# A change to a kernel

A Trainium2 kernel in raw Bass. Each change is traced through the code before it is run; then its result is given, and at the end why.

## The inputs

The reference program's inputs, by name, type and shape:

~~~text
r_dense: float32 [2048, 13]
r_sparse_idx: int32 [2048, 26]
L0_rec_emb_tables: float32 [26, 12500, 64]
L0_rec_dw1: float32 [13, 64]
L0_rec_db1: float32 [64]
L0_rec_dw2: float32 [64, 64]
L0_rec_db2: float32 [64]
L0_rec_ow1: float32 [2079, 512]
L0_rec_ob1: float32 [512]
L0_rec_ow2: float32 [512, 256]
L0_rec_ob2: float32 [256]
L0_rec_ow3: float32 [256, 128]
L0_rec_ob3: float32 [128]
L0_rec_ow4: float32 [128, 1]
L0_rec_ob4: float32 [1]
~~~

## The kernel

This version passes the check below.

~~~python
from contextlib import ExitStack
import numpy as np
import concourse.bass as bass
from concourse import mybir
F32 = mybir.dt.float32
I32 = mybir.dt.int32
U32 = mybir.dt.uint32
ALU = mybir.AluOpType
ACT = mybir.ActivationFunctionType
P = 128
GROUPS = [(0, 4), (4, 8), (8, 12), (12, 13)]
BATCHES = [(0, 4), (4, 8), (8, 12), (12, 14), (14, 16)]
def kernel_body(
    nc: bass.Bass,
    dense_t: bass.AP,
    idx: bass.AP,
    first: bass.AP,
    table: bass.AP,
    dw1: bass.AP,
    dw2: bass.AP,
    ow1: bass.AP,
    ow1_pairs: bass.AP,
    ow2: bass.AP,
    ow3: bass.AP,
    ow4: bass.AP,
    biases: bass.AP,
    ident: bass.AP,
    out: bass.AP,
    V: int,
):
    ND, B = dense_t.shape
    D = dw1.shape[1]
    H1, H2, H3 = ow1.shape[1], ow2.shape[1], ow3.shape[1]
    TILES = B // P
    NF = idx.shape[2]
    NP = NF // 2
    SLOTS = NF + 1
    NDELTA = (SLOTS - 1) // 2
    NPAIR = SLOTS * NDELTA
    QUAD = 32
    PC = 3
    PR = ow1_pairs.shape[0] // PC
    M1, M2 = H1 // P, H2 // P
    CHUNK = 512
    RING = 4
    NG = len(GROUPS)
    N = max(b - a for a, b in BATCHES) * P
    SETS = P // QUAD
    HALF = QUAD // 2
    GCOLS = SETS * SLOTS
    assert PR * PC >= NPAIR + 1 and PR <= P and 2 * D == P and H3 == P and H1 == CHUNK and GROUPS[-1][1] == NP
    assert TILES == BATCHES[-1][1] == 16
    with ExitStack() as ctx:
        def sb(name, shape, dt=F32):
            return ctx.enter_context(nc.sbuf_tensor(name, shape, dt))
        def psum(name, shape):
            return ctx.enter_context(nc.psum_tensor(name, shape, F32))
        def sem(name):
            return ctx.enter_context(nc.semaphore(name))
        tr_ps = psum("tr_ps", [P, 2, CHUNK])
        gram_ps = psum("gram_ps", [P, SETS, CHUNK])
        l1_ps = [psum(f"l1_ps{i}", [P, CHUNK]) for i in range(2)]
        first_sb = sb("first_sb", [P, 2, NF], I32)
        idx_raw = sb("idx_raw", [P, TILES, NF], I32)
        wrap = sb("wrap", [P, TILES, NF])
        idx_f = sb("idx_f", [P, TILES, NF])
        rows = sb("rows", [P, TILES, NF], U32)
        emb = sb("emb", [P, RING, NP, 2 * D])
        feat = [sb(f"feat{i}", [P, NP, P]) for i in range(2)]
        slots = [sb(f"slots{i}", [P, HALF, SETS, QUAD]) for i in range(2)]
        gram_c = sb("gram_c", [P, QUAD, SLOTS])
        gram_b = [sb(f"gram_b{i}", [P, SLOTS + NDELTA, QUAD]) for i in range(2)]
        pairs_b = [sb(f"pairs_b{i}", [P, PC * PR]) for i in range(2)]
        pairs = [sb(f"pairs{i}", [PR, PC, P]) for i in range(2)]
        dense_sb = sb("dense_sb", [ND, B])
        dense_h = sb("dense_h", [D, B])
        dense_e = sb("dense_e", [D, B])
        dw1_sb = sb("dw1_sb", [ND, D])
        dw2_sb = sb("dw2_sb", [D, D])
        w1_sb = sb("w1_sb", [P, NP, H1])
        w1d_sb = sb("w1d_sb", [D, H1])
        w1p_sb = sb("w1p_sb", [PR, PC, H1])
        w2_sb = sb("w2_sb", [P, M1, H2])
        w3_sb = sb("w3_sb", [P, M2, H3])
        w4_sb = sb("w4_sb", [P, 1])
        bias_sb = sb("bias_sb", [P, 6])
        ident_sb = sb("ident_sb", [P, P])
        h1 = [sb(f"h1_{i}", [P, H1]) for i in range(2)]
        h1t = [sb(f"h1t{i}", [P, M1, N]) for i in range(2)]
        h2 = sb("h2", [P, M2, N])
        h3 = sb("h3", [P, N])
        y = sb("y", [1, B])
        OB2, OB3, DB1, DB2, OB4 = 0, M2, M2 + 1, M2 + 2, M2 + 3
        first_in = sem("first_in")
        idx_in = sem("idx_in")
        dense_w_in = sem("dense_w_in")
        ident_in = sem("ident_in")
        w1_in = [sem(f"w1_in{n}") for n in range(NG)]
        w1x_in = sem("w1x_in")
        w234_in = sem("w234_in")
        gathered = [[sem(f"gathered{r}_{n}") for n in range(NG)] for r in range(RING)]
        out_stored = sem("out_stored")
        idx_step = sem("idx_step")
        rows_in = sem("rows_in")
        consts_in = sem("consts_in")
        dense1_done = sem("dense1_done")
        dense2_done = sem("dense2_done")
        dense_h_ready = sem("dense_h_ready")
        dense_e_ready = sem("dense_e_ready")
        transposed = sem("transposed")
        feat_act = sem("feat_act")
        feat_dve = sem("feat_dve")
        dense_slot = sem("dense_slot")
        slots_act = sem("slots_act")
        slots_dve = sem("slots_dve")
        gram_done = sem("gram_done")
        gram_act = sem("gram_act")
        gram_dve = sem("gram_dve")
        gram_turned = sem("gram_turned")
        gram_ext = sem("gram_ext")
        pairs_picked = sem("pairs_picked")
        pairs_turned = sem("pairs_turned")
        pairs_in = sem("pairs_in")
        l1_done = sem("l1_done")
        h1_ready = sem("h1_ready")
        h1_turned = sem("h1_turned")
        h1t_ready = sem("h1t_ready")
        l2_done = sem("l2_done")
        l3_done = sem("l3_done")
        l4_done = sem("l4_done")
        upper_out = sem("upper_out")
        w1_dram = ow1[D:D + NP * P, :].rearrange("(k p) n -> p k n", p=P)
        block = ctx.enter_context(nc.Block())
        LOOP = TILES - 2
        def stage(t):
            b, s = divmod(t - 5, 4)
            return (b, s) if b >= 0 else (None, None)
        def upper_cols(b):
            return (BATCHES[b][1] - BATCHES[b][0]) * P
        @block.sync
        def _(sp):
            sp.dma_start(first_sb[:], first).then_inc(first_in, 16)
            sp.dma_start(ident_sb[:], ident).then_inc(ident_in, 16)
            for n, (a, b) in enumerate(GROUPS):
                sp.dma_start(w1_sb[:, a:b, :], w1_dram[:, a:b, :]).then_inc(w1_in[n], 16)
            sp.dma_start(w1d_sb[:], ow1[0:D, :]).then_inc(w1x_in, 16)
            sp.dma_start(w1p_sb[:], ow1_pairs.rearrange("(c r) n -> r c n", r=PR)).then_inc(w1x_in, 16)
            sp.dma_start(w2_sb[:], ow2.rearrange("(k p) n -> p k n", p=P)).then_inc(w234_in, 16)
            sp.dma_start(w3_sb[:], ow3.rearrange("(k p) n -> p k n", p=P)).then_inc(w234_in, 16)
            sp.dma_start(w4_sb[:], ow4).then_inc(w234_in, 16)
            for b, (a, e) in enumerate(BATCHES):
                sp.wait_ge(upper_out, 4 * b + 4)
                sp.dma_start(out[a * P:e * P, :].rearrange("b o -> o b"), y[:, a * P:e * P]).then_inc(out_stored, 16)
            sp.wait_ge(out_stored, 16 * len(BATCHES))
        @block.gpsimd
        def _(pool):
            for t in range(TILES):
                pool.wait_ge(rows_in, min(t, 1) + 1)
                if t >= 1:
                    pool.wait_ge(transposed, (t - 1) * NG + 1)
                for n, (a, b) in enumerate(GROUPS):
                    for c in range(2 * a, 2 * b):
                        pool.indirect_dma_start(
                            out=emb[:, t % RING, c // 2, c % 2 * D:(c % 2 + 1) * D], out_offset=None, in_=table,
                            in_offset=bass.IndirectOffsetOnAxis(ap=rows[:, t, c:c + 1], axis=0),
                        ).then_inc(gathered[t % RING][n], 16)
        @block.vector
        def _(dve):
            step = 0
            for a, b in ((0, 1), (1, TILES)):
                if a == 0:
                    dve.wait_ge(first_in, 16)
                    r = first_sb[:, 1:2, :]
                else:
                    dve.wait_ge(idx_in, 16)
                    r = idx_raw[:, a:b, :]
                w, f = wrap[:, a:b, :], idx_f[:, a:b, :]
                base = first_sb[:, 0:1, :].to_broadcast([P, b - a, NF])
                nc.vector.tensor_scalar(w, r, 0.0, float(V), ALU.is_lt, ALU.mult).then_inc(idx_step, 1)
                dve.wait_ge(idx_step, step + 1)
                nc.vector.scalar_tensor_tensor(out=f, in0=r, scalar=float(-V), in1=w,
                                               op0=ALU.max, op1=ALU.add).then_inc(idx_step, 1)
                dve.wait_ge(idx_step, step + 2)
                nc.vector.scalar_tensor_tensor(out=rows[:, a:b, :], in0=f, scalar=float(V - 1), in1=base,
                                               op0=ALU.min, op1=ALU.add).then_inc(rows_in, 1)
                step += 2
            for i in range(2):
                nc.vector.memset(slots[i][:, :, :, SLOTS:QUAD], 0.0).then_inc(consts_in, 1)
                nc.vector.memset(pairs_b[i][:, NPAIR:NPAIR + 1], 1.0).then_inc(consts_in, 1)
                nc.vector.memset(pairs_b[i][:, NPAIR + 1:PC * PR], 0.0).then_inc(consts_in, 1)
            dve.wait_ge(dense_w_in, 4 * 16)
            def evac_features(t, n):
                a, b = GROUPS[n]
                src = tr_ps[:, n % 2, 0:(b - a) * P].rearrange("p (k c) -> p k c", c=P)
                dve.wait_ge(transposed, t * NG + n + 1)
                nc.vector.tensor_copy(feat[t % 2][:, a:b, :], src).then_inc(feat_dve, 1)
            def odd_slots(t):
                dve.wait_ge(feat_act, 2 * t + 2)
                dve.wait_ge(feat_dve, 2 * t + 2)
                for h in range(2):
                    src = feat[t % 2][D:P].rearrange("p k (c h j) -> p h j c k", h=2, j=HALF)[:, h]
                    last = nc.vector.tensor_copy(slots[t % 2][h * D:(h + 1) * D, :, :, NP:2 * NP], src)
                last.then_inc(slots_dve, 1)
            def pairs_copy(t):
                dve.wait_ge(pairs_turned, t + 1)
                nc.vector.tensor_copy(pairs[t % 2][:], tr_ps[0:PR, 0, 0:PC * P].rearrange(
                    "p (c b) -> p c b", b=P)).then_inc(pairs_in, 1)
            def hidden1_turn(t):
                dve.wait_ge(h1_turned, t + 1)
                b = sum(t >= e for _, e in BATCHES)
                c = (t - BATCHES[b][0]) * P
                nc.vector.tensor_copy(h1t[b % 2][:, :, c:c + P],
                                      l1_ps[t % 2][:].rearrange("p (m b) -> p m b", b=P)).then_inc(h1t_ready, 1)
            def gram_copies(t, half):
                dve.wait_ge(gram_done, 2 * t + half + 1)
                if half == 0 and t >= 1:
                    dve.wait_ge(gram_turned, t)
                for q in (2, 3):
                    rows_q = slice(q * QUAD, (q + 1) * QUAD)
                    src = gram_ps[rows_q, :, 0:SETS * GCOLS].rearrange(
                        "p (h k) (r c g) -> p h k r c g", h=2, r=SETS, c=SETS)[:, :, :, :, q, :]
                    dst = gram_c[rows_q].rearrange("p (h w k r) g -> p h w k r g", h=2, w=2, k=2)[:, :, half]
                    last = nc.vector.tensor_copy(dst, src)
                last.then_inc(gram_dve, 1)
            def turn_gram(t):
                dve.wait_ge(gram_act, 2 * t + 2)
                dve.wait_ge(gram_dve, 2 * t + 2)
                if t >= 2:
                    dve.wait_ge(pairs_picked, t - 1)
                nc.vector.transpose(gram_b[t % 2][:, 0:SLOTS, :],
                                    gram_c[:].rearrange("p i g -> p g i")).then_inc(gram_turned, 1)
            def hidden2(b):
                n = upper_cols(b)
                dve.wait_ge(l2_done, 2 * b + 2)
                nc.vector.tensor_scalar(h2[:, 1, 0:n], tr_ps[:, 1, 0:n], bias_sb[:, OB2 + 1:OB2 + 2], 0.0,
                                        ALU.add, ALU.max).then_inc(upper_out, 1)
            for t in range(LOOP):
                if t >= 1:
                    gram_copies(t - 1, 0)
                if stage(t - 1)[1] == 1:
                    hidden2(stage(t - 1)[0])
                if t >= 2:
                    pairs_copy(t - 2)
                if t >= 1:
                    gram_copies(t - 1, 1)
                    turn_gram(t - 1)
                if t >= 2:
                    hidden1_turn(t - 2)
                evac_features(t, 1)
                evac_features(t, 3)
                odd_slots(t)
            gram_copies(13, 0)
            pairs_copy(12)
            gram_copies(13, 1)
            turn_gram(13)
            hidden2(2)
            hidden1_turn(12)
            evac_features(14, 1)
            evac_features(14, 3)
            odd_slots(14)
            gram_copies(14, 0)
            pairs_copy(13)
            gram_copies(14, 1)
            turn_gram(14)
            hidden1_turn(13)
            pairs_copy(14)
            evac_features(15, 1)
            evac_features(15, 3)
            odd_slots(15)
            gram_copies(15, 0)
            hidden1_turn(14)
            gram_copies(15, 1)
            turn_gram(15)
            hidden2(3)
            pairs_copy(15)
            hidden1_turn(15)
            hidden2(4)
        @block.scalar
        def _(act):
            act.dma_start(idx_raw[:], idx).then_inc(idx_in, 16)
            act.dma_start(bias_sb[:], biases).then_inc(dense_w_in, 16)
            act.dma_start(dense_sb[:], dense_t).then_inc(dense_w_in, 16)
            act.dma_start(dw1_sb[:], dw1).then_inc(dense_w_in, 16)
            act.dma_start(dw2_sb[:], dw2).then_inc(dense_w_in, 16)
            act.wait_ge(dense_w_in, 4 * 16)
            for c in range(B // CHUNK):
                cols = slice(c * CHUNK, (c + 1) * CHUNK)
                act.wait_ge(dense1_done, c + 1)
                nc.scalar.activation(dense_h[:, cols], gram_ps[0:D, c, :], ACT.Relu,
                                     bias=bias_sb[0:D, DB1:DB1 + 1]).then_inc(dense_h_ready, 1)
            for c in range(B // CHUNK):
                cols = slice(c * CHUNK, (c + 1) * CHUNK)
                act.wait_ge(dense2_done, c + 1)
                nc.scalar.activation(dense_e[:, cols], gram_ps[0:D, c, :], ACT.Relu,
                                     bias=bias_sb[0:D, DB2:DB2 + 1]).then_inc(dense_e_ready, 1)
            act.wait_ge(dense_e_ready, B // CHUNK)
            def evac_features(t, n):
                a, b = GROUPS[n]
                src = tr_ps[:, n % 2, 0:(b - a) * P].rearrange("p (k c) -> p k c", c=P)
                act.wait_ge(transposed, t * NG + n + 1)
                nc.scalar.copy(feat[t % 2][:, a:b, :], src).then_inc(feat_act, 1)
            def even_slots(t):
                act.wait_ge(feat_act, 2 * t + 2)
                act.wait_ge(feat_dve, 2 * t + 2)
                for h in range(2):
                    src = feat[t % 2][0:D].rearrange("p k (c h j) -> p h j c k", h=2, j=HALF)[:, h]
                    last = nc.scalar.copy(slots[t % 2][h * D:(h + 1) * D, :, :, 0:NP], src)
                last.then_inc(slots_act, 1)
            def gram_copies(t, half):
                act.wait_ge(gram_done, 2 * t + half + 1)
                if half == 0 and t >= 1:
                    act.wait_ge(gram_turned, t)
                for q in (0, 1):
                    rows_q = slice(q * QUAD, (q + 1) * QUAD)
                    src = gram_ps[rows_q, :, 0:SETS * GCOLS].rearrange(
                        "p (h k) (r c g) -> p h k r c g", h=2, r=SETS, c=SETS)[:, :, :, :, q, :]
                    dst = gram_c[rows_q].rearrange("p (h w k r) g -> p h w k r g", h=2, w=2, k=2)[:, :, half]
                    last = nc.scalar.copy(dst, src)
                last.then_inc(gram_act, 1)
            def pick_pairs(t):
                act.wait_ge(gram_turned, t + 1)
                g = gram_b[t % 2]
                nc.scalar.copy(g[:, SLOTS:SLOTS + NDELTA, SLOTS - NDELTA:SLOTS],
                               g[:, 0:NDELTA, SLOTS - NDELTA:SLOTS]).then_inc(gram_ext, 1)
                act.wait_ge(gram_ext, t + 1)
                flat = g[:].rearrange("p g f -> p (g f)")
                src = bass.AP(tensor=flat.tensor, offset=flat.offset + QUAD,
                              ap=[flat.ap[0], [QUAD + 1, SLOTS], [QUAD, NDELTA]])
                nc.scalar.copy(pairs_b[t % 2][:, 0:NPAIR].rearrange("p (s d) -> p s d", d=NDELTA), src).then_inc(
                    pairs_picked, 1)
            def hidden1(t):
                act.wait_ge(l1_done, t + 1)
                nc.scalar.activation(h1[t % 2][:], l1_ps[t % 2][:], ACT.Relu).then_inc(h1_ready, 1)
            def hidden2(b):
                n = upper_cols(b)
                act.wait_ge(l2_done, 2 * b + 1)
                nc.scalar.activation(h2[:, 0, 0:n], tr_ps[:, 1, 0:n], ACT.Relu,
                                     bias=bias_sb[:, OB2:OB2 + 1]).then_inc(upper_out, 1)
            def hidden3(b):
                n = upper_cols(b)
                act.wait_ge(l3_done, b + 1)
                nc.scalar.activation(h3[:, 0:n], tr_ps[:, 1, 0:n], ACT.Relu,
                                     bias=bias_sb[:, OB3:OB3 + 1]).then_inc(upper_out, 1)
            def result(b):
                n, c = upper_cols(b), BATCHES[b][0] * P
                act.wait_ge(l4_done, b + 1)
                nc.scalar.activation(y[0:1, c:c + n], tr_ps[0:1, 1, 0:n], ACT.Identity,
                                     bias=bias_sb[0:1, OB4:OB4 + 1]).then_inc(upper_out, 1)
            def dense_slots(t):
                src = dense_e[:, t * P:(t + 1) * P].rearrange("p (c h j) -> p h j c", h=2, j=HALF)
                for h in range(2):
                    last = nc.scalar.copy(slots[t % 2][h * D:(h + 1) * D, :, :, NF], src[:, h])
                last.then_inc(dense_slot, 1)
            for t in range(LOOP):
                if t >= 1:
                    gram_copies(t - 1, 0)
                b, s = stage(t - 1)
                if s == 0:
                    hidden2(b)
                elif s == 2:
                    hidden3(b)
                elif s == 3:
                    result(b)
                if t >= 1:
                    gram_copies(t - 1, 1)
                if t >= 2:
                    hidden1(t - 2)
                if t >= 1:
                    pick_pairs(t - 1)
                evac_features(t, 0)
                evac_features(t, 2)
                dense_slots(t)
                even_slots(t)
            gram_copies(13, 0)
            hidden2(2)
            gram_copies(13, 1)
            hidden1(12)
            pick_pairs(13)
            evac_features(14, 0)
            evac_features(14, 2)
            dense_slots(14)
            even_slots(14)
            gram_copies(14, 0)
            hidden3(2)
            gram_copies(14, 1)
            hidden1(13)
            pick_pairs(14)
            result(2)
            evac_features(15, 0)
            hidden1(14)
            evac_features(15, 2)
            dense_slots(15)
            even_slots(15)
            gram_copies(15, 0)
            gram_copies(15, 1)
            hidden2(3)
            pick_pairs(15)
            hidden3(3)
            result(3)
            hidden1(15)
            hidden2(4)
            hidden3(4)
            result(4)
        @block.tensor
        def _(pe):
            pe.wait_ge(dense_w_in, 4 * 16)
            for c in range(B // CHUNK):
                nc.tensor.matmul(gram_ps[0:D, c, :], dw1_sb[:], dense_sb[:, c * CHUNK:(c + 1) * CHUNK],
                                 start=True, stop=True).then_inc(dense1_done, 1)
            for c in range(B // CHUNK):
                pe.wait_ge(dense_h_ready, c + 1)
                nc.tensor.matmul(gram_ps[0:D, c, :], dw2_sb[:], dense_h[:, c * CHUNK:(c + 1) * CHUNK],
                                 start=True, stop=True).then_inc(dense2_done, 1)
            pe.wait_ge(ident_in, 16)
            pe.wait_ge(consts_in, 6)
            pe.wait_ge(dense_e_ready, B // CHUNK)
            def transposes(t, n):
                a, b = GROUPS[n]
                if 2 * t + n // 2 > 0:
                    pe.wait_ge((feat_act, feat_dve)[n % 2], 2 * t + n // 2)
                if n == 0 and t >= 2:
                    pe.wait_ge(pairs_in, min(t - 1, 14))
                if n == 2 and t == 15:
                    pe.wait_ge(pairs_in, 15)
                pe.wait_ge(gathered[t % RING][n], (t // RING + 1) * 32 * (b - a))
                for k in range(a, b):
                    last = nc.tensor.transpose(tr_ps[:, n % 2, (k - a) * P:(k - a + 1) * P], emb[:, t % RING, k, :],
                                               ident_sb[:])
                last.then_inc(transposed, 1)
            def turn_pairs(t, evacuated):
                pe.wait_ge(feat_act, evacuated)
                if t >= 1:
                    pe.wait_ge(pairs_in, t)
                pe.wait_ge(pairs_picked, t + 1)
                for c in range(PC):
                    mm = nc.tensor.transpose(tr_ps[0:PR, 0, c * P:(c + 1) * P],
                                             pairs_b[t % 2][:, c * PR:(c + 1) * PR], ident_sb[:])
                mm.then_inc(pairs_turned, 1)
            def gram(t, half):
                if half == 0:
                    pe.wait_ge(dense_slot, t + 1)
                    pe.wait_ge(slots_act, t + 1)
                    pe.wait_ge(slots_dve, t + 1)
                if 2 * t + half > 0:
                    pe.wait_ge(gram_act, 2 * t + half)
                    pe.wait_ge(gram_dve, 2 * t + half)
                for j in range(half * HALF // 2, (half + 1) * HALF // 2):
                    for h in range(2):
                        x = slots[t % 2][h * D:(h + 1) * D, j]
                        bank, r = 2 * h + j // SETS % 2, j % SETS
                        mm = nc.tensor.matmul(gram_ps[:, bank, r * GCOLS:(r + 1) * GCOLS],
                                              x.rearrange("p c f -> p (c f)"), x[:, :, 0:SLOTS],
                                              start=True, stop=True)
                mm.then_inc(gram_done, 1)
            def features1(t, a, b):
                for n in range(a, b):
                    if n == 0:
                        if t == 0:
                            pe.wait_ge(w1x_in, 32)
                            for w in w1_in:
                                pe.wait_ge(w, 16)
                        if t >= 2:
                            pe.wait_ge(h1t_ready, t - 1)
                        nc.tensor.matmul(l1_ps[t % 2][:], dense_e[:, t * P:(t + 1) * P], w1d_sb[:],
                                         start=True, stop=False)
                    else:
                        if n in (1, 9):
                            pe.wait_ge(feat_act, 2 * t + 1 + n // 9)
                        if n in (5, 13):
                            pe.wait_ge(feat_dve, 2 * t + 1 + n // 13)
                        nc.tensor.matmul(l1_ps[t % 2][:], feat[t % 2][:, n - 1, :], w1_sb[:, n - 1, :],
                                         start=False, stop=False)
            def pairs1(t):
                pe.wait_ge(pairs_in, t + 1)
                for c in range(PC):
                    mm = nc.tensor.matmul(l1_ps[t % 2][:], pairs[t % 2][:, c, :], w1p_sb[:, c, :],
                                          start=False, stop=c == PC - 1)
                mm.then_inc(l1_done, 1)
            def turn_hidden1(t):
                pe.wait_ge(h1_ready, t + 1)
                for m in range(M1):
                    mm = nc.tensor.transpose(l1_ps[t % 2][:, m * P:(m + 1) * P], h1[t % 2][:, m * P:(m + 1) * P],
                                             ident_sb[:])
                mm.then_inc(h1_turned, 1)
            def upper(b, s, newest):
                n = upper_cols(b)
                pe.wait_ge(feat_dve, 2 * newest + 2)
                if b + s > 0:
                    pe.wait_ge(upper_out, 4 * b + s)
                if s == 0:
                    pe.wait_ge(h1t_ready, BATCHES[b][1])
                    if b == 0:
                        pe.wait_ge(w234_in, 48)
                if s in (0, 1):
                    for k in range(M1):
                        mm = nc.tensor.matmul(tr_ps[:, 1, 0:n], w2_sb[:, k, s * P:(s + 1) * P], h1t[b % 2][:, k, 0:n],
                                              start=(k == 0), stop=(k == M1 - 1))
                    mm.then_inc(l2_done, 1)
                elif s == 2:
                    for k in range(M2):
                        mm = nc.tensor.matmul(tr_ps[:, 1, 0:n], w3_sb[:, k, :], h2[:, k, 0:n],
                                              start=(k == 0), stop=(k == M2 - 1))
                    mm.then_inc(l3_done, 1)
                else:
                    nc.tensor.matmul(tr_ps[0:1, 1, 0:n], w4_sb[:], h3[:, 0:n], start=True, stop=True).then_inc(l4_done, 1)
            for t in range(LOOP):
                if t >= 2:
                    turn_pairs(t - 2, 2 * t)
                if t >= 1:
                    gram(t - 1, 1)
                if t >= 2:
                    pairs1(t - 2)
                transposes(t, 0)
                if t >= 2:
                    turn_hidden1(t - 2)
                features1(t, 0, 5)
                if stage(t - 1)[0] is not None:
                    pe.wait_ge(upper_out, 4 * stage(t - 1)[0] + stage(t - 1)[1] + 1)
                transposes(t, 1)
                features1(t, 5, 9)
                transposes(t, 2)
                transposes(t, 3)
                features1(t, 9, 14)
                gram(t, 0)
                if stage(t)[0] is not None:
                    upper(*stage(t), t)
            turn_pairs(12, 28)
            gram(13, 1)
            pairs1(12)
            upper(2, 1, 13)
            transposes(14, 0)
            turn_hidden1(12)
            features1(14, 0, 5)
            pe.wait_ge(upper_out, 10)
            transposes(14, 1)
            features1(14, 5, 9)
            transposes(14, 2)
            transposes(14, 3)
            features1(14, 9, 14)
            gram(14, 0)
            upper(2, 2, 14)
            turn_pairs(13, 30)
            gram(14, 1)
            pairs1(13)
            upper(2, 3, 14)
            transposes(15, 0)
            turn_hidden1(13)
            features1(15, 0, 5)
            turn_pairs(14, 31)
            pe.wait_ge(upper_out, 12)
            transposes(15, 1)
            features1(15, 5, 9)
            pairs1(14)
            transposes(15, 2)
            transposes(15, 3)
            features1(15, 9, 12)
            gram(15, 0)
            turn_hidden1(14)
            features1(15, 12, 14)
            gram(15, 1)
            for s in range(4):
                upper(3, s, 15)
            turn_pairs(15, 32)
            pairs1(15)
            turn_hidden1(15)
            for s in range(4):
                upper(4, s, 15)
def pair_rows(slots, deltas, emb_of_slot):
    n = len(emb_of_slot)
    number = {}
    for f in range(n):
        for g in range(f + 1, n):
            number[f, g] = len(number)
    order = []
    for s in range(slots):
        for d in range(1, deltas + 1):
            f, g = emb_of_slot[s], emb_of_slot[(s + d) % slots]
            order.append(number[min(f, g), max(f, g)])
    return order
def kernel(**inputs):
    import numpy as _np
    import concourse.bacc as _bacc
    from concourse import mybir as _mybir
    from concourse.bass_utils import run_bass_kernel_spmd as _run
    x = {k.removeprefix("L0_rec_"): _np.asarray(v) for k, v in inputs.items()}
    NF, V, D = x["emb_tables"].shape
    B = x["r_dense"].shape[0]
    NP, SLOTS = NF // 2, NF + 1
    tiles = B // P
    idx = x["r_sparse_idx"].reshape(tiles, P, NF).transpose(1, 0, 2)
    emb_of_slot = [2 * k + 1 for k in range(NP)] + [2 * k + 2 for k in range(NP)] + [0]
    ow1_pairs = _np.zeros((3 * 118, x["ow1"].shape[1]), _np.float32)
    ow1_pairs[0:351] = x["ow1"][SLOTS * D:][_np.array(pair_rows(SLOTS, NF // 2, emb_of_slot))]
    ow1_pairs[351] = x["ob1"]
    biases = _np.zeros((P, 6), _np.float32)
    biases[:, 0:2] = x["ob2"].reshape(2, P).T
    biases[:, 2] = x["ob3"]
    biases[0:D, 3] = x["db1"]
    biases[0:D, 4] = x["db2"]
    biases[0, 5] = x["ob4"][0]
    base = _np.tile(_np.arange(NF, dtype=_np.int32) * V, (P, 1))
    arrays = {
        "dense_t_dram": x["r_dense"].T,
        "idx_dram": idx,
        "first_dram": _np.stack([base, idx[:, 0]], axis=1),
        "table_dram": x["emb_tables"].reshape(NF * V, D),
        "dw1_dram": x["dw1"],
        "dw2_dram": x["dw2"],
        "ow1_dram": x["ow1"],
        "ow1_pairs_dram": ow1_pairs,
        "ow2_dram": x["ow2"],
        "ow3_dram": x["ow3"],
        "ow4_dram": x["ow4"],
        "biases_dram": biases,
        "ident_dram": _np.eye(P, dtype=_np.float32),
    }
    arrays = {k: _np.ascontiguousarray(v) for k, v in arrays.items()}
    nc = _bacc.Bacc("TRN2", target_bir_lowering=False, num_devices=1)
    args = [nc.dram_tensor(k, a.shape, _mybir.dt.from_np(a.dtype), kind="ExternalInput").ap()
            for k, a in arrays.items()]
    args.append(nc.dram_tensor("out_dram", (B, 1), F32, kind="ExternalOutput").ap())
    kernel_body(nc, *args, V)
    r = _run(nc, [arrays], core_ids=[0])
    return r.results[0]["out_dram"]
~~~

## The check

Each version is built for the chip and then run in the instruction-level simulator with its race detector on. The run must end, and the outputs must be finite and agree with the reference within bounds. A version can fail by a data race, a semaphore race, a deadlock, NaN or inf, wrong values, a read of memory that it has not written, or a refusal by the build. The simulator fills memory that was never written with NaN and refuses most reads of bytes that still belong to an earlier tile. The race detector takes semaphore waits and drains, with what follows from them, as order. Queue order serves between TensorE's matmuls and transposes, except in the row-tile case below; on another engine it does not order a compute instruction's write after an earlier compute instruction's read, whatever the distance. It also counts as data races, when nothing orders them, two engines on one PSUM bank and 32-partition quadrant, reads included; two matmuls from different row tiles of one tiling mode into one bank and quadrant; and two Pool instructions in which different Q7 cores both read or both write the same 16 partitions, the cores being counted from each operand's start partition. A wait on an engine's compute instruction covers its earlier compute instructions. Most reads of SBUF or PSUM bytes last written under another tensor's name are refused, padding included.

## Change 1, to the kernel above

~~~diff
--- before.py
+++ after.py
@@ -9,12 +9,15 @@
 ACT = mybir.ActivationFunctionType
 P = 128
 GROUPS = [(0, 4), (4, 8), (8, 12), (12, 13)]
+ROW_TILES = [2, 4, 6, 8, 10, 12, 15]
+ROWS_AT_ONCE = 8
 BATCHES = [(0, 4), (4, 8), (8, 12), (12, 14), (14, 16)]
 def kernel_body(
     nc: bass.Bass,
     dense_t: bass.AP,
     idx: bass.AP,
     first: bass.AP,
+    row_idx: bass.AP,
     table: bass.AP,
     dw1: bass.AP,
     dw2: bass.AP,
@@ -65,6 +68,10 @@
         wrap = sb("wrap", [P, TILES, NF])
         idx_f = sb("idx_f", [P, TILES, NF])
         rows = sb("rows", [P, TILES, NF], U32)
+        row_raw = sb("row_raw", [1, len(ROW_TILES), P], I32)
+        row_wrap = sb("row_wrap", [1, len(ROW_TILES), P])
+        row_f = sb("row_f", [1, len(ROW_TILES), P])
+        row_of = sb("row_of", [1, len(ROW_TILES), P], I32)
         emb = sb("emb", [P, RING, NP, 2 * D])
         feat = [sb(f"feat{i}", [P, NP, P]) for i in range(2)]
         slots = [sb(f"slots{i}", [P, HALF, SETS, QUAD]) for i in range(2)]
@@ -99,6 +106,9 @@
         w1x_in = sem("w1x_in")
         w234_in = sem("w234_in")
         gathered = [[sem(f"gathered{r}_{n}") for n in range(NG)] for r in range(RING)]
+        row_gathered = [sem(f"row_gathered{i}") for i in range(len(ROW_TILES))]
+        row_idx_in = sem("row_idx_in")
+        row_step = sem("row_step")
         out_stored = sem("out_stored")
         idx_step = sem("idx_step")
         rows_in = sem("rows_in")
@@ -148,6 +158,17 @@
             sp.dma_start(w2_sb[:], ow2.rearrange("(k p) n -> p k n", p=P)).then_inc(w234_in, 16)
             sp.dma_start(w3_sb[:], ow3.rearrange("(k p) n -> p k n", p=P)).then_inc(w234_in, 16)
             sp.dma_start(w4_sb[:], ow4).then_inc(w234_in, 16)
+            sp.wait_ge(row_step, 3)
+            for i, t in enumerate(ROW_TILES):
+                if t >= RING:
+                    sp.wait_ge(transposed, (t - RING + 1) * NG)
+                for p in range(0, P, ROWS_AT_ONCE):
+                    _, r = nc.values_load_multi_w_load_instructions(
+                        row_of[0:1, i, p:p + ROWS_AT_ONCE], engines=[mybir.EngineType.SP], min_val=0,
+                        max_val=NF * V - 1, skip_runtime_bounds_check_because="DVE clamps every row number")
+                    for k in range(ROWS_AT_ONCE):
+                        sp.dma_start(emb[p + k:p + k + 1, t % RING, NP - 1, D:2 * D],
+                                     table[bass.ds(r[k], 1), :]).then_inc(row_gathered[i], 16)
             for b, (a, e) in enumerate(BATCHES):
                 sp.wait_ge(upper_out, 4 * b + 4)
                 sp.dma_start(out[a * P:e * P, :].rearrange("b o -> o b"), y[:, a * P:e * P]).then_inc(out_stored, 16)
@@ -159,7 +180,7 @@
                 if t >= 1:
                     pool.wait_ge(transposed, (t - 1) * NG + 1)
                 for n, (a, b) in enumerate(GROUPS):
-                    for c in range(2 * a, 2 * b):
+                    for c in range(2 * a, 2 * b - (b == NP and t in ROW_TILES)):
                         pool.indirect_dma_start(
                             out=emb[:, t % RING, c // 2, c % 2 * D:(c % 2 + 1) * D], out_offset=None, in_=table,
                             in_offset=bass.IndirectOffsetOnAxis(ap=rows[:, t, c:c + 1], axis=0),
@@ -184,6 +205,14 @@
                 nc.vector.scalar_tensor_tensor(out=rows[:, a:b, :], in0=f, scalar=float(V - 1), in1=base,
                                                op0=ALU.min, op1=ALU.add).then_inc(rows_in, 1)
                 step += 2
+            dve.wait_ge(row_idx_in, 16)
+            nc.vector.tensor_scalar(row_wrap[:], row_raw[:], 0.0, float(V), ALU.is_lt, ALU.mult).then_inc(row_step, 1)
+            dve.wait_ge(row_step, 1)
+            nc.vector.scalar_tensor_tensor(out=row_f[:], in0=row_raw[:], scalar=float(-V), in1=row_wrap[:],
+                                           op0=ALU.max, op1=ALU.add).then_inc(row_step, 1)
+            dve.wait_ge(row_step, 2)
+            nc.vector.tensor_scalar(row_of[:], row_f[:], float(V - 1), float((NF - 1) * V),
+                                    ALU.min, ALU.add).then_inc(row_step, 1)
             for i in range(2):
                 nc.vector.memset(slots[i][:, :, :, SLOTS:QUAD], 0.0).then_inc(consts_in, 1)
                 nc.vector.memset(pairs_b[i][:, NPAIR:NPAIR + 1], 1.0).then_inc(consts_in, 1)
@@ -278,6 +307,7 @@
         @block.scalar
         def _(act):
             act.dma_start(idx_raw[:], idx).then_inc(idx_in, 16)
+            act.dma_start(row_raw[:], row_idx).then_inc(row_idx_in, 16)
             act.dma_start(bias_sb[:], biases).then_inc(dense_w_in, 16)
             act.dma_start(dense_sb[:], dense_t).then_inc(dense_w_in, 16)
             act.dma_start(dw1_sb[:], dw1).then_inc(dense_w_in, 16)
@@ -422,7 +452,10 @@
                     pe.wait_ge(pairs_in, min(t - 1, 14))
                 if n == 2 and t == 15:
                     pe.wait_ge(pairs_in, 15)
-                pe.wait_ge(gathered[t % RING][n], (t // RING + 1) * 32 * (b - a))
+                by_row = [u for u in ROW_TILES if u % RING == t % RING and u <= t and b == NP]
+                pe.wait_ge(gathered[t % RING][n], (t // RING + 1) * 32 * (b - a) - 16 * len(by_row))
+                if t in by_row:
+                    pe.wait_ge(row_gathered[ROW_TILES.index(t)], 16 * P)
                 for k in range(a, b):
                     last = nc.tensor.transpose(tr_ps[:, n % 2, (k - a) * P:(k - a + 1) * P], emb[:, t % RING, k, :],
                                                ident_sb[:])
@@ -603,6 +636,7 @@
         "dense_t_dram": x["r_dense"].T,
         "idx_dram": idx,
         "first_dram": _np.stack([base, idx[:, 0]], axis=1),
+        "row_idx_dram": _np.stack([idx[:, t, NF - 1] for t in ROW_TILES])[None],
         "table_dram": x["emb_tables"].reshape(NF * V, D),
         "dw1_dram": x["dw1"],
         "dw2_dram": x["dw2"],
~~~

### Trace

1. Hunks in diff order.
 - Constants `ROW_TILES` (7 tiles) and `ROWS_AT_ONCE = 8`; new argument `row_idx` between `first` and `table`.
 - Four SBUF tensors `row_raw`, `row_wrap`, `row_f`, `row_of`, each [1, 7, 128] of 4 bytes.
 - Semaphores `row_gathered[0..6]`, `row_idx_in`, `row_step`.
 - SP: waits, register loads from `row_of`, 128 one-row DMAs per listed tile into `emb[.., NP-1, D:2*D]`, placed ahead of the output stores.
 - Pool: column 25 is skipped in listed tiles.
 - DVE: three instructions that compute row numbers.
 - ACT: a DMA into `row_raw`.
 - PE: the `gathered` count for group 3 is reduced, and a `row_gathered` wait is added.
 - Host: `row_idx_dram`.

2. Host array and argument order. `idx` is [P, tiles, NF]; `idx[:, t, NF - 1]` is [128]; seven stacked give [7, 128], and `[None]` gives [1, 7, 128], the shape of `row_raw`. The dictionary order is dense_t, idx, first, row_idx, table, which is the signature's order. The dtype is that of `idx`, which already loads into an I32 tensor.

3. SBUF space. Per partition the old tensors sum to: emb 26624, feat 13312, slots 16384, gram_c 3456, gram_b 10240, pairs_b 2832, pairs 3072, the three dense tensors 24576, dw1 and dw2 512, w1 26624, w1d 2048, w1p 6144, w2 4096, w3 1024, w4, bias and ident 540, h1 4096, h1t 16384, h2 4096, h3 2048, y 8192, first_sb 208, the four index tensors 6656. The total is 183164 bytes. The new ones add 4 × 3584 = 14336, for 197500. The Trainium skill's SBUF page gives about 208 KiB (212992) usable per partition, so some 15 KiB remain.

4. DVE chain. Who writes `row_raw` before its read? `act.dma_start(row_raw[:], row_idx).then_inc(row_idx_in, 16)`, and `dve.wait_ge(row_idx_in, 16)` precedes the first read. ACT issues this DMA as its second instruction with no wait before it. The second DVE instruction reads `row_wrap` after `row_step` 1; the third reads `row_f` after `row_step` 2. All operands start at partition 0, so the two SBUF inputs share a quadrant.

5. Row numbers. A raw value of -1 gives wrap = V, max(-1, -V) + V = V-1, min V-1, plus 25·V: the last row of table 25. A raw value of 7 gives 25·V + 7. This is the arithmetic of the existing path with base `c * V`. The output goes to I32 from integral fp32 values, and the existing code already forms the same sums in fp32.

6. SP register loads. `sp.wait_ge(row_step, 3)` is met only after the third DVE instruction completes, so the read of `row_of` is ordered. `row_of[0:1, i, p:p + 8]` has eight int32 values; `p` runs 0, 8, …, 120, and with `k` to 7 every partition 0..127 is written once. Could the registers run out over 112 loads? Each group's eight values die with its eight DMAs, and the Bacc layer allocates registers. The inside of the load helper and its keyword arguments are not printed, so nothing can be concluded there.

7. DMA shapes. The destination `emb[p+k:p+k+1, t % 4, 12, 64:128]` is [1, 64]; the source `table[bass.ds(r[k], 1), :]` is [1, 64]. Both are fp32, so there is no cast, and SP may issue it. The maximum index NF·V-1 lies inside the table. Each run is 256 bytes with few descriptors.

8. Pool skip. For group (12, 13) the range is 24..25 normally and 24..24 in a listed tile. Column 24 writes columns 0:64 of pair 12; the SP rows write 64:128. The two writers of one tile are disjoint, and every byte of the pair has a writer.

9. PE counts for group 3.
 - Slot 0, t = 0: 32 - 0; Pool gives 32. t = 4: 64-16 = 48; Pool 32+16. t = 8: 96-32 = 64; Pool 64. t = 12: 128-48 = 80; Pool 80.
 - Slot 2, t = 2: 32-16 = 16. t = 6: 64-32 = 32. t = 10: 96-48 = 48. t = 14: 128-48 = 80; Pool 48+32 = 80.
 - Slot 3, t = 3, 7, 11: 32, 64, 96. t = 15: 128-16 = 112; Pool 96+16 = 112.
 - Slot 1 has no listed tile. For groups 0..2, `b == NP` is false and the list is empty, so the old counts stand.

10. Can a `gathered` wait be filled by a later tile's increments? Pool issues tile t+4 only after `transposed` ≥ (t+3)·4+1, which follows PE's group 3 wait of tile t. Likewise each `row_gathered[i]` serves one tile, and PE waits for 16·128 = 2048, the full total of 128 DMAs. The Trainium skill's DMA page says that intermediate counts do not tell which bytes landed; the full sum is the sound form.

11. Slot reuse by SP. For t = 4 SP waits `transposed` ≥ 4, meaning all four groups of tile 0 are read. For t = 6 it waits 12 (tile 2 read), for t = 12 36 (tile 8 read), for t = 15 48 (tile 11 read). Tile 2 is the first use of slot 2. The last increment of each tile is group 3, the reader of the bytes concerned, so the wait covers that read. The previous writer of those bytes, Pool or SP, was itself waited for by PE before that transpose, so write after write is ordered as well.

12. Slot reuse by Pool after SP rows. At t = 14 Pool writes column 25 of slot 2, last written by SP for tile 10. Pool waits `transposed` ≥ 53; PE had waited `row_gathered[4]` before tile 10's group 3. Ordered.

13. Deadlock? SP's output stores now follow the rows of tile 15, which wait for `transposed` 48. No engine other than SP waits on `out_stored`. For tile 4, SP needs tile 0 transposed; PE at tile 0 needs weights whose DMAs SP issued before the row loop. DVE's row work depends only on ACT's DMA and comes before `consts_in`, with no back edge. Each SP wait concerns a tile four earlier than the one it feeds, so no cycle forms.

14. Late `upper_out` waits. SP may reach them when the count is already higher; the waits are ≥, and the count only rises. `y` columns are written once per batch, so a late store reads the same values.

15. Semaphores: nine are added to about sixty, against the 256 on the core, of which some are reserved. The count of 2048 on one semaphore exceeds the old maximum of 512; the Trainium skill does not say what a semaphore's ceiling is.

16. Weighing. No ordering, count or value fault was found. The riskiest access is the SP row write into a reused ring slot, closed by `sp.wait_ge(transposed, (t - RING + 1) * NG)` on one side and `pe.wait_ge(row_gathered[...], 16 * P)` on the other. The residue of doubt is the register load helper at build. The forecast is that the version will pass.

Verdict before the run: it passes the check (chance of passing: 83 in 100).

### Result

The version passed the check. It also gave the right result on a Trainium2 chip.

## Why change 1 passed

A near version failed with a data race:

~~~text
RaceCondition: Single-core race (core 0)
WRITE(emb) without proper synchronization with prior op WRITE(emb) that updates sp_got to 16, but this WRITE only waited on sp_got >= 0. Both are SDMA packets (numbered per (queue, engine) ring, over the whole run, in the order their producers registered them): prior is packets on HWDGE queue of SP (qSPDynamicHW) engines 0 (#11 on engine 0); current is packets on SWDGE queue 0 (qPoolDynamic) engines 0,1,2,3,4,5,6,7,8,9,10,11,12,13,14,15 (#415 on engine 0): different DMA queues, and nothing but a waited semaphore orders packets across queues. Remedy: wait the earlier DMA's semaphore before issu [cut]
[cut]
~~~

From that version to this one (the hunks that bear on the fault; 7 others are left out):

~~~diff
--- before.py
+++ after.py
@@ -10,4 +10,6 @@
 P = 128
 GROUPS = [(0, 4), (4, 8), (8, 12), (12, 13)]
+ROW_TILES = [2, 4, 6, 8, 10, 12, 15]
+ROWS_AT_ONCE = 8
 BATCHES = [(0, 4), (4, 8), (8, 12), (12, 14), (14, 16)]
 def kernel_body(
@@ -104,4 +107,7 @@
         w234_in = sem("w234_in")
         gathered = [[sem(f"gathered{r}_{n}") for n in range(NG)] for r in range(RING)]
+        row_gathered = [sem(f"row_gathered{i}") for i in range(len(ROW_TILES))]
+        row_idx_in = sem("row_idx_in")
+        row_step = sem("row_step")
         out_stored = sem("out_stored")
         idx_step = sem("idx_step")
@@ -153,10 +159,15 @@
             sp.dma_start(w3_sb[:], ow3.rearrange("(k p) n -> p k n", p=P)).then_inc(w234_in, 16)
             sp.dma_start(w4_sb[:], ow4).then_inc(w234_in, 16)
-            sp.wait_ge(sp_in, 1)
-            sp.wait_ge(transposed, 11 * NG + 4)
-            for p0 in range(0, P, 4):
-                _, v = nc.values_load_multi_w_load_instructions(sp_rows[0:1, p0:p0 + 4], engines=[mybir.EngineType.SP], min_val=0, max_val=NF * V - 1)
-                for k in range(4):
-                    sp.dma_start(emb[p0 + k:p0 + k + 1, 3, NP - 1, D:2 * D], table[bass.ds(v[k], 1), :]).then_inc(sp_got, 16)
+            sp.wait_ge(row_step, 3)
+            for i, t in enumerate(ROW_TILES):
+                if t >= RING:
+                    sp.wait_ge(transposed, (t - RING + 1) * NG)
+                for p in range(0, P, ROWS_AT_ONCE):
+                    _, r = nc.values_load_multi_w_load_instructions(
+                        row_of[0:1, i, p:p + ROWS_AT_ONCE], engines=[mybir.EngineType.SP], min_val=0,
+                        max_val=NF * V - 1, skip_runtime_bounds_check_because="DVE clamps every row number")
+                    for k in range(ROWS_AT_ONCE):
+                        sp.dma_start(emb[p + k:p + k + 1, t % RING, NP - 1, D:2 * D],
+                                     table[bass.ds(r[k], 1), :]).then_inc(row_gathered[i], 16)
             for b, (a, e) in enumerate(BATCHES):
                 sp.wait_ge(upper_out, 4 * b + 4)
@@ -170,5 +181,5 @@
                     pool.wait_ge(transposed, (t - 1) * NG + 1)
                 for n, (a, b) in enumerate(GROUPS):
-                    for c in range(2 * a, 2 * b):
+                    for c in range(2 * a, 2 * b - (b == NP and t in ROW_TILES)):
                         pool.indirect_dma_start(
                             out=emb[:, t % RING, c // 2, c % 2 * D:(c % 2 + 1) * D], out_offset=None, in_=table,
@@ -434,5 +453,8 @@
                 if n == 2 and t == 15:
                     pe.wait_ge(pairs_in, 15)
-                pe.wait_ge(gathered[t % RING][n], (t // RING + 1) * 32 * (b - a))
+                by_row = [u for u in ROW_TILES if u % RING == t % RING and u <= t and b == NP]
+                pe.wait_ge(gathered[t % RING][n], (t // RING + 1) * 32 * (b - a) - 16 * len(by_row))
+                if t in by_row:
+                    pe.wait_ge(row_gathered[ROW_TILES.index(t)], 16 * P)
                 for k in range(a, b):
                     last = nc.tensor.transpose(tr_ps[:, n % 2, (k - a) * P:(k - a + 1) * P], emb[:, t % RING, k, :],
~~~

The easiest place to break is `emb[..., NP - 1, D:2 * D]`: in a listed tile SP and Pool could both write it. The Trainium skill's DMA page states the rule: only a waited completion semaphore orders DMAs on different queues. The message says the same of packets across queues.

The near version issued SP row writes into slot 3 after `transposed` reached 11 * 4 + 4 = 48, while Pool still ran `range(2 * a, 2 * b)`. Its column 25 of tile 15 (15 % 4 = 3) lands on the same bytes, and Pool never waits for `sp_got`. The message names that clash: a prior SP write, a current SWDGE write that "only waited on sp_got >= 0". Packet #415 is likely the last gather, since 16 * 26 - 1 = 415 counting from 0.

Here `2 * b - (b == NP and t in ROW_TILES)` drops column 25 in listed tiles, so each byte has one writer per tile. Between tiles, SP waits `(t - RING + 1) * NG`, and PE waits `16 * P` = 2048 on a `row_gathered` of that tile's own before its group 3 transpose. A later Pool write, as at tile 14, therefore follows SP's tile 10 rows through `transposed` ≥ 53. The reduced `gathered` target matches the dropped increments.

The trace in hindsight. The forecast was right. Step 8 decided it, with steps 9 to 12 for the counts and the slot reuse. One false step: 13 says "DVE's row work depends only on ACT's DMA"; on the DVE queue it also stands behind `dve.wait_ge(first_in, 16)`, fed by SP's first DMA. That DMA is issued before any SP wait, so no cycle follows. The recounted sums hold: 197500 bytes, 48, 64, 80 and 112 for `gathered`, and nine new semaphores.

Step 6 rests on a guess about register lifetimes and on the unprinted load helper. The result settles that doubt for this build, and the 2048 count of step 15 as well, in the simulator and on the chip.

To carry over. When some of a buffer's DMA writes move to another engine's queue, check that the old queue drops exactly those writes, that the consumer's count falls by the same amount, and that each later writer of those bytes is ordered behind a wait on the full completion count.
